# Reordering of the vector engine's per-pair work in the pipelined perceiver layer: first-layernorm statistics, quantised-FFN product and attention-output residual

A Trainium2 kernel in raw Bass, reviewed for correctness before it was run.

## The reference

~~~python
import numpy as np
import jax
import jax.numpy as jnp
def _softmax(x, axis=-1):
    return jax.nn.softmax(x, axis=axis)
def _gelu(x):
    return jax.nn.gelu(x, approximate=True)
def _silu(x):
    return jax.nn.silu(x)
def _sigmoid(x):
    return jax.nn.sigmoid(x)
def _layernorm(x, axis=-1, eps=1e-05):
    m = jnp.mean(x, axis=axis, keepdims=True)
    v = jnp.var(x, axis=axis, keepdims=True)
    return (x - m) / jnp.sqrt(v + eps)
def _scatter_add(tgt, idx, src, axis=0):
    return tgt.at[idx].add(src)
def _segment_sum(src, seg, n):
    return jax.ops.segment_sum(src, seg, n)
kernel_name = 'mk_perceiver_d1_seqx_r8_3b9205'
def setup_inputs(seed: int=0):
    np.random.seed(seed)
    _w = jnp.asarray
    def _rec_inputs():
        import jax
        import jax.numpy as jnp
        _rk = jax.random.key(seed)
        x = -0.0003929 + 0.9999 * jax.random.normal(jax.random.fold_in(_rk, 1), (32, 64, 512), jnp.float32)
        _lenS = 64 - jax.random.randint(jax.random.fold_in(_rk, 7), (32,), 0, max(1, 64 // 4) + 1, jnp.int32)
        _lenS2 = 128 - jax.random.randint(jax.random.fold_in(_rk, 8), (32,), 0, max(1, 128 // 4) + 1, jnp.int32)
        _ctx_4096P = jax.random.normal(jax.random.fold_in(_rk, 11), (32, 16, 512), jnp.float32)
        _ctx_4096c = jax.random.dirichlet(jax.random.fold_in(_rk, 511), 0.3 * jnp.ones((16,), jnp.float32), (32, 128))
        _ctx_4096t = jnp.einsum('bsk,bkd->bsd', _ctx_4096c, _ctx_4096P)
        _ctx_4096t = _ctx_4096t * jax.lax.rsqrt(jnp.mean(jnp.square(_ctx_4096t)) + 1e-12) * 0.953939
        ctx_4096 = 2.81802e-05 + 1.00001 * (_ctx_4096t + 0.3 * jax.random.normal(jax.random.fold_in(_rk, 611), (32, 128, 512), jnp.float32))
        return (x, ctx_4096)
    x, ctx_4096 = _rec_inputs()
    def _L0_xattn_setup():
        import jax, jax.numpy as jnp
        import numpy as np
        B, N, NKV = (2, 256, 256)
        E = 512
        H = 16
        HD = E // H
        LQ = E // 8
        LKV = E // 16
        key = jax.random.key(seed)
        ks = jax.random.split(key, 6)
        Q = jax.random.normal(ks[0], (B, N, E), dtype=jnp.float32)
        K = jax.random.normal(ks[1], (B, NKV, E), dtype=jnp.float32)
        Wq_d = jax.random.normal(ks[2], (E, LQ), dtype=jnp.float32) / np.sqrt(E)
        W_qk = jax.random.normal(ks[3], (LQ, H * LKV), dtype=jnp.float32) / np.sqrt(LQ)
        Wkv_d = jax.random.normal(ks[4], (E, LKV), dtype=jnp.float32) / np.sqrt(E)
        Wv_u = jax.random.normal(ks[5], (LKV, H * HD), dtype=jnp.float32) / np.sqrt(LKV)
        return {'Q': Q, 'K': K, 'Wq_d': Wq_d, 'W_qk': W_qk, 'Wkv_d': Wkv_d, 'Wv_u': Wv_u}
    _L0_xattn_all = _L0_xattn_setup()
    _L0_xattn_in = {k: v for k, v in _L0_xattn_all.items() if k in ('Wq_d', 'W_qk', 'Wkv_d', 'Wv_u')}
    del _L0_xattn_all
    def _L0_attn_setup():
        import jax, jax.numpy as jnp
        import numpy as np
        H = 512
        D = H // 4
        key = jax.random.key(seed)
        k1, k2, k3, k4, k5 = jax.random.split(key, 5)
        x = jax.random.normal(k1, (4, 512, H), dtype=jnp.float32)
        s_in = 1.0 / np.sqrt(H)
        Wqkv = jax.random.normal(k2, (H, 3 * D), dtype=jnp.float32) * s_in
        bqkv = jax.random.normal(k3, (3 * D,), dtype=jnp.float32) * 0.01
        Wo = jax.random.normal(k4, (D, H), dtype=jnp.float32) * (1.0 / np.sqrt(D))
        bo = jax.random.normal(k5, (H,), dtype=jnp.float32) * 0.01
        return {'x': x, 'Wqkv': Wqkv, 'bqkv': bqkv, 'Wo': Wo, 'bo': bo}
    _L0_attn_all = _L0_attn_setup()
    _L0_attn_in = {k: v for k, v in _L0_attn_all.items() if k in ('Wqkv', 'bqkv', 'Wo', 'bo')}
    del _L0_attn_all
    def _L0_ffn_setup():
        import jax, jax.numpy as jnp
        import numpy as np
        IN_FEATURES = 512
        OUT_FEATURES = 512
        BATCH, SEQ = (4, 512)
        def hadamard_matrix(size: int) -> np.ndarray:
            h = np.ones((1, 1), dtype=np.float32)
            block = np.array([[1.0, 1.0], [1.0, -1.0]], dtype=np.float32) / np.sqrt(2.0, dtype=np.float32)
            while h.shape[0] < size:
                h = np.kron(block, h).astype(np.float32)
            return h
        def quantize_activations_4bit(x):
            scale = jnp.clip(jax.lax.stop_gradient(jnp.max(jnp.abs(x), axis=-1, keepdims=True)), 1e-05, None) / 7.0
            q = jnp.clip(jnp.round(x / scale), -8.0, 7.0) * scale
            return x + jax.lax.stop_gradient(q - x)
        def ternary_quantize_ste(w):
            scale = jnp.clip(jax.lax.stop_gradient(jnp.mean(jnp.abs(w), axis=1, keepdims=True)), 1e-05, None)
            n = w / scale
            ternary = jnp.where(n > 0.5, 1.0, jnp.where(n < -0.5, -1.0, 0.0))
            q = ternary * scale
            return w + jax.lax.stop_gradient(q - w)
        key = jax.random.key(seed)
        kx, kw = jax.random.split(key)
        x = jax.random.normal(kx, (BATCH, SEQ, IN_FEATURES), dtype=jnp.float32)
        bound = 1.0 / np.sqrt(IN_FEATURES)
        weight = jax.random.uniform(kw, (OUT_FEATURES, IN_FEATURES), minval=-bound, maxval=bound, dtype=jnp.float32)
        hadamard = jnp.asarray(hadamard_matrix(IN_FEATURES))
        return {'x': x, 'weight': weight, 'hadamard': hadamard}
    _L0_ffn_all = _L0_ffn_setup()
    _L0_ffn_in = {k: v for k, v in _L0_ffn_all.items() if k in ('weight', 'hadamard')}
    del _L0_ffn_all
    return {'x': x, 'ctx_4096': ctx_4096, 'L0_xattn_Wq_d': _L0_xattn_in['Wq_d'], 'L0_xattn_W_qk': _L0_xattn_in['W_qk'], 'L0_xattn_Wkv_d': _L0_xattn_in['Wkv_d'], 'L0_xattn_Wv_u': _L0_xattn_in['Wv_u'], 'L0_attn_Wqkv': _L0_attn_in['Wqkv'], 'L0_attn_bqkv': _L0_attn_in['bqkv'], 'L0_attn_Wo': _L0_attn_in['Wo'], 'L0_attn_bo': _L0_attn_in['bo'], 'L0_ffn_weight': _L0_ffn_in['weight'], 'L0_ffn_hadamard': _L0_ffn_in['hadamard']}
def reference(x, ctx_4096, L0_xattn_Wq_d, L0_xattn_W_qk, L0_xattn_Wkv_d, L0_xattn_Wv_u, L0_attn_Wqkv, L0_attn_bqkv, L0_attn_Wo, L0_attn_bo, L0_ffn_weight, L0_ffn_hadamard):
    import jax
    import jax.numpy as jnp
    def _L0_xattn_ref(Q, K, Wq_d, W_qk, Wkv_d, Wv_u):
        import jax, jax.numpy as jnp
        import numpy as np
        B, N, NKV = (2, 256, 256)
        E = 512
        H = 16
        HD = E // H
        LQ = E // 8
        LKV = E // 16
        b, n, _ = Q.shape
        nkv = K.shape[1]
        C_q = Q @ Wq_d
        C_kv = K @ Wkv_d
        CqWqk = (C_q @ W_qk).reshape(b, n, H, LKV)
        scores = jnp.einsum('bnhl,bkl->bhnk', CqWqk, C_kv) / jnp.sqrt(jnp.asarray(LKV, dtype=Q.dtype))
        attn = jax.nn.softmax(scores, axis=-1)
        V_up = (C_kv @ Wv_u).reshape(b, nkv, H, HD)
        out = jnp.einsum('bhnk,bkhd->bnhd', attn, V_up)
        return out.reshape(b, n, H * HD)
    def _L0_attn_ref(x, Wqkv, bqkv, Wo, bo):
        import jax, jax.numpy as jnp
        import numpy as np
        H = 512
        D = H // 4
        B, S, C = x.shape
        d = C // 4
        qkv = jnp.einsum('bsc,cf->bsf', x, Wqkv) + bqkv
        qkv = qkv.reshape(B, S, 3, d)
        q, k, v = (qkv[:, :, 0], qkv[:, :, 1], qkv[:, :, 2])
        scale = 1.0 / jnp.sqrt(jnp.float32(d)).astype(x.dtype)
        attn = jnp.einsum('bqd,bkd->bqk', q, k) * scale
        attn = jax.nn.softmax(attn, axis=-1)
        out = jnp.einsum('bqk,bkd->bqd', attn, v)
        return jnp.einsum('bqd,dc->bqc', out, Wo) + bo
    def _L0_ffn_ref(x, weight, hadamard):
        import jax, jax.numpy as jnp
        import numpy as np
        IN_FEATURES = 512
        OUT_FEATURES = 512
        BATCH, SEQ = (4, 512)
        def hadamard_matrix(size: int) -> np.ndarray:
            h = np.ones((1, 1), dtype=np.float32)
            block = np.array([[1.0, 1.0], [1.0, -1.0]], dtype=np.float32) / np.sqrt(2.0, dtype=np.float32)
            while h.shape[0] < size:
                h = np.kron(block, h).astype(np.float32)
            return h
        def quantize_activations_4bit(x):
            scale = jnp.clip(jax.lax.stop_gradient(jnp.max(jnp.abs(x), axis=-1, keepdims=True)), 1e-05, None) / 7.0
            q = jnp.clip(jnp.round(x / scale), -8.0, 7.0) * scale
            return x + jax.lax.stop_gradient(q - x)
        def ternary_quantize_ste(w):
            scale = jnp.clip(jax.lax.stop_gradient(jnp.mean(jnp.abs(w), axis=1, keepdims=True)), 1e-05, None)
            n = w / scale
            ternary = jnp.where(n > 0.5, 1.0, jnp.where(n < -0.5, -1.0, 0.0))
            q = ternary * scale
            return w + jax.lax.stop_gradient(q - w)
        xh = x @ hadamard
        xq = quantize_activations_4bit(xh)
        wq = ternary_quantize_ste(weight)
        return jnp.einsum('bsd,od->bso', xq, wq)
    x = x + _L0_xattn_ref(_layernorm(x, axis=-1), ctx_4096, L0_xattn_Wq_d, L0_xattn_W_qk, L0_xattn_Wkv_d, L0_xattn_Wv_u)
    x = x + _L0_attn_ref(_layernorm(x, axis=-1), L0_attn_Wqkv, L0_attn_bqkv, L0_attn_Wo, L0_attn_bo)
    x = x + _L0_ffn_ref(_layernorm(x, axis=-1), L0_ffn_weight, L0_ffn_hadamard)
    return x
_drawn_inputs = setup_inputs
def setup_inputs(seed=0):
    import zlib
    import numpy as np
    out = dict(_drawn_inputs(seed))
    spreads = {}
    factors = {'L0_attn_bqkv': 3.173, 'L0_attn_bo': 3.387}
    for name, (base, spread) in spreads.items():
        noise = np.random.default_rng([zlib.crc32(name.encode()), seed]).standard_normal(out[name].shape)
        drawn = base * np.exp(spread * noise) if base else spread * noise
        out[name] = jnp.asarray(drawn.astype(out[name].dtype))
    for name, factor in factors.items():
        out[name] = (out[name] * factor).astype(out[name].dtype)
    return out
~~~

## The kernel before

This version passed the check below.

~~~python
from contextlib import ExitStack
import numpy as np
import concourse.bass as bass
from concourse import mybir
F32 = mybir.dt.float32
BF16 = mybir.dt.bfloat16
ALU = mybir.AluOpType
ACT = mybir.ActivationFunctionType
AX = mybir.AxisListType
P = 128
B, SQ, SKV, E = 32, 64, 128, 512
PAIRS = B // 2
EC = E // P
NH, LAT = 16, 32
LQ = E // 8
D2 = E // 4
EPS = 1e-5
ROUND = 1.5 * 2.0 ** 23
QMAX, QMIN, FLOOR = 7.0, -8.0, 1e-5
def perceiver_kernel(nc, x_rows, x_cols, ctx_cols, wq_d, w_qk, wkv_d, wv_u, wqkv, bqkv, wo, bo, weight, hadamard, out):
    with ExitStack() as ctx:
        def sb(name, shape, dt=F32):
            return ctx.enter_context(nc.sbuf_tensor(name, shape, dt))
        def sem(name):
            return ctx.enter_context(nc.semaphore(name))
        wq_raw = sb("wq_raw", [P, EC, LQ])
        wq_c = sb("wq_c", [P, EC, LQ])
        wkv_s = sb("wkv_s", [P, EC, LAT])
        wqk2 = sb("wqk2", [P, E])
        wv_bd = sb("wv_bd", [P, EC, P])
        wqkv_s = sb("wqkv_s", [P, EC, 3 * D2])
        b_qkv = sb("b_qkv", [P, 3])
        wo_s = sb("wo_s", [P, E])
        bo_row = sb("bo_row", [P, E])
        bv_wide = sb("bv_wide", [P, P])
        const_row = sb("const_row", [P, E])
        had_s = sb("had_s", [P, EC, E])
        w_rows = sb("w_rows", [P, EC, E])
        w_neg = sb("w_neg", [P, E])
        tern = sb("tern", [P, EC, E], BF16)
        tern_t = sb("tern_t", [P, EC, E], BF16)
        w_abs = sb("w_abs", [P, EC])
        w_scale = sb("w_scale", [P, EC])
        w_half = sb("w_half", [P, EC])
        w_nhalf = sb("w_nhalf", [P, EC])
        w_wide = sb("w_wide", [P, EC, P])
        scale_row = sb("scale_row", [P, E])
        ident = sb("ident", [P, P])
        ident_b = sb("ident_b", [P, P], BF16)
        fold = sb("fold", [P, LAT])
        fold4 = sb("fold4", [P, 4, LAT])
        mean_w = sb("mean_w", [P, P])
        power = sb("power", [P, 1])
        score_scale = sb("score_scale", [P, 1])
        xt = sb("xt", [P, 2, EC, P])
        ct = sb("ct", [P, 2, EC, 2 * SKV])
        xr = sb("xr", [P, 2, E])
        stat1 = sb("stat1", [P, 6])
        mv1 = sb("mv1", [P, 2])
        var1 = sb("var1", [P, 1])
        rstd1 = sb("rstd1", [P, 1])
        rstd1_d = sb("rstd1_d", [P, 2])
        cq = sb("cq", [P, P])
        ckv_p = sb("ckv_p", [P, 2 * SKV])
        ckv_t = sb("ckv_t", [P, 2, SKV])
        q_t = sb("q_t", [P, 2, EC, SQ])
        ckv_n = sb("ckv_n", [P, 2, 2, LAT])
        mx = sb("mx", [P, 2, 8])
        prob = sb("prob", [P, 2, 8, SKV])
        prob_t = sb("prob_t", [P, 2, 8, P])
        sum_a = sb("sum_a", [P, 2, 8])
        rsum = sb("rsum", [P, EC, 4])
        u_t = sb("u_t", [P, EC, P])
        xm = sb("xm", [P, NH, LAT])
        x2 = sb("x2", [P, E])
        stat2 = sb("stat2", [P, 6])
        mv2 = sb("mv2", [P, 2])
        aux2 = sb("aux2", [P, 2])
        rstd2 = sb("rstd2", [P, 1])
        x2n = sb("x2n", [P, E])
        x2b = sb("x2b", [P, E])
        x2t = sb("x2t", [P, EC, P])
        q2 = sb("q2", [P, P])
        k2 = sb("k2", [P, P])
        v2 = sb("v2", [P, P])
        mx2 = sb("mx2", [P, 1])
        s2s = sb("s2s", [P, SQ])
        p2 = sb("p2", [P, P])
        sum2 = sb("sum2", [P, 1])
        rsum2 = sb("rsum2", [P, 1])
        p2t = sb("p2t", [P, P])
        o2t = sb("o2t", [P, P])
        x3 = sb("x3", [P, 2, E])
        stat3 = sb("stat3", [P, 6])
        mv3 = sb("mv3", [P, 2])
        aux3 = sb("aux3", [P, 2])
        rstd3 = sb("rstd3", [P, 1])
        x3n = sb("x3n", [P, E])
        x3t = sb("x3t", [P, EC, P])
        amax = sb("amax", [P, 1])
        qscale = sb("qscale", [P, 1])
        qinv = sb("qinv", [P, 1])
        z = sb("z", [P, E])
        qi = sb("qi", [P, E], BF16)
        qi_t = sb("qi_t", [P, EC, P], BF16)
        prod = sb("prod", [P, E])
        res = sb("res", [P, 2, E])
        ps = ctx.enter_context(nc.psum_tensor("ps", [P, 8, 512], F32))
        W0, W1, W2, W3 = 4, 5, 6, 7
        qit_bank = ps[:, W3, :].bitcast(BF16)[:, 0:E]
        ld_w = {k: sem("ld_" + k) for k in ("wq", "wkv", "wqk", "wv", "wqkv", "b", "wo", "w", "had")}
        ld_xt = [sem(f"ld_xt{i}") for i in range(2)]
        ld_ct = [sem(f"ld_ct{i}") for i in range(2)]
        ld_xr = [sem(f"ld_xr{i}") for i in range(2)]
        res_free = [sem(f"res_free{i}") for i in range(2)]
        (consts_set, ident_set, zero_wv, mean_made, wq_ready, wabs_done, wscale_done, whalf_done, neg_done,
         tern_done, ternt_made, ternt_read, fold_made, wide_done, row_made, row_read, cb_made, const_ready, bvw_done) = [sem(n) for n in (
            "consts_set", "ident_set", "zero_wv", "mean_made", "wq_ready", "wabs_done", "wscale_done", "whalf_done",
            "neg_done", "tern_done", "ternt_made", "ternt_read", "fold_made", "wide_done", "row_made", "row_read", "cb_made",
            "const_ready", "bvw_done")]
        names = ("cq", "ckvp", "ckvt", "qt", "ckvn", "s", "u", "xo", "x2t", "qkv", "s2", "p2t", "o2t", "wo", "x3t",
                 "had", "qit", "int")
        made = {k: sem("made_" + k) for k in names}
        read = {k: sem("read_" + k) for k in names}
        pt_made, pt_read = sem("pt_made"), [sem("pt_read_act"), sem("pt_read_dve")]
        done = {k: sem("done_" + k) for k in (
            "stat1", "mv1", "var1", "rstd1", "rstd1d", "mx", "exp", "rsum", "xm", "stat2", "mv2", "aux2", "rstd2", "x2n",
            "x2b", "mx2", "s2s", "exp2", "rsum2", "stat3", "mv3", "aux3", "rstd3", "x3n", "amax", "qscale", "qinv", "z",
            "qi", "res")}
        def after(eng, s, pair, per=1):
            if isinstance(pair, int) and pair < 0:
                return
            eng.wait_ge(s, (pair + 1) * per)
        def pipeline(eng, body):
            body(0, 0, 0, True, False, False, False)
            body(1, 0, 1, True, True, False, False)
            body(2, 1, 0, True, True, True, False)
            body(3, 1, 1, True, True, True, True)
            with eng.Fori(2, PAIRS // 2) as j:
                body(j * 2, j, 0, True, True, True, True)
                body(j * 2 + 1, j, 1, True, True, True, True)
            body(PAIRS, PAIRS // 2, 0, False, True, True, True)
            body(PAIRS + 1, PAIRS // 2, 1, False, False, True, True)
            body(PAIRS + 2, PAIRS // 2 + 1, 0, False, False, False, True)
        def pt_copy(eng, copy, a, g):
            eng.wait_ge(pt_made, a * 4 + g + 1)
            after(eng, made["u"], a - 1)
            return copy(prob_t[:, g // 2, 4 * (g % 2):4 * (g % 2) + 4, :],
                        ps[:, g, :].rearrange("p (i t) -> p i t", i=4))
        block = ctx.enter_context(nc.Block())
        @block.sync
        def _(sp):
            def load(pair, par):
                after(sp, made["cq"], pair - 2)
                sp.dma_start(xt[:, par], x_cols[bass.ds(pair, 1)].rearrange("o p c t -> (o p) c t")).then_inc(ld_xt[par], 16)
                after(sp, made["ckvp"], pair - 2)
                sp.dma_start(ct[:, par], ctx_cols[bass.ds(pair, 1)].rearrange("o p c t -> (o p) c t")).then_inc(ld_ct[par], 16)
                after(sp, read["xo"], pair - 2)
                sp.dma_start(xr[:, par], x_rows[bass.ds(pair, 1)].rearrange("o p e -> (o p) e")).then_inc(ld_xr[par], 16)
            def store(pair, par):
                after(sp, done["res"], pair)
                sp.dma_start(out[bass.ds(pair, 1)].rearrange("o p e -> (o p) e"), res[:, par]).then_inc(res_free[par], 16)
            sp.dma_start(wq_raw[:], wq_d.rearrange("(c p) n -> p c n", p=P)).then_inc(ld_w["wq"], 16)
            sp.dma_start(wkv_s[:], wkv_d.rearrange("(c p) n -> p c n", p=P)).then_inc(ld_w["wkv"], 16)
            load(0, 0)
            for r in range(2):
                sp.dma_start(wqk2[64 * r:64 * r + 64, :], w_qk).then_inc(ld_w["wqk"], 16)
            sp.dma_start(w_rows[:], weight.rearrange("(c p) n -> p c n", p=P)).then_inc(ld_w["w"], 16)
            load(1, 1)
            sp.wait_ge(zero_wv, 1)
            for r in range(4):
                sp.dma_start(wv_bd[32 * r:32 * r + 32, :, 32 * r:32 * r + 32],
                             wv_u.rearrange("l (c r d) -> l c r d", c=EC, r=4)[:, :, r, :]).then_inc(ld_w["wv"], 16)
            for s in range(3):
                sp.dma_start(b_qkv[:, s:s + 1], bqkv.rearrange("(s p o) -> s p o", p=P, o=1)[s]).then_inc(ld_w["b"], 16)
            sp.dma_start(bo_row[:], bo.rearrange("(o n) -> o n", o=1).to_broadcast([P, E])).then_inc(ld_w["b"], 16)
            sp.dma_start(wo_s[:], wo).then_inc(ld_w["wo"], 16)
            sp.dma_start(wqkv_s[:], wqkv.rearrange("(c p) n -> p c n", p=P)).then_inc(ld_w["wqkv"], 16)
            sp.dma_start(had_s[:], hadamard.rearrange("(c p) n -> p c n", p=P)).then_inc(ld_w["had"], 16)
            load(2, 0)
            load(3, 1)
            with sp.Fori(2, PAIRS // 2) as j:
                load(j * 2, 0)
                store(j * 2 - 4, 0)
                load(j * 2 + 1, 1)
                store(j * 2 - 3, 1)
            for p in range(PAIRS - 4, PAIRS):
                store(p, p % 2)
            for par in range(2):
                sp.wait_ge(res_free[par], 16 * (1 + PAIRS // 2))
        @block.gpsimd
        def _(pool):
            nc.gpsimd.memset(mean_w[:], 1.0 / E).then_inc(consts_set, 1)
            nc.gpsimd.memset(power[:], -0.5).then_inc(consts_set, 1)
            nc.gpsimd.memset(score_scale[:], float(LAT) ** -0.5).then_inc(consts_set, 1)
            nc.gpsimd.memset(ident[:], 0.0).then_inc(ident_set, 1)
            nc.gpsimd.memset(ident_b[:], 0.0).then_inc(ident_set, 1)
            nc.gpsimd.memset(p2[:], 0.0).then_inc(consts_set, 1)
            pool.wait_ge(ident_set, 2)
            for m in (ident, ident_b):
                nc.gpsimd.affine_select(out=m[:], in_=m[:], compare_op=ALU.not_equal, fill=1.0, base=0,
                                        pattern=[[-1, P]], channel_multiplier=1).then_inc(ident_set, 1)
            nc.gpsimd.memset(wv_bd[:], 0.0).then_inc(zero_wv, 1)
            pool.wait_ge(consts_set, 4)
            for par in range(2):
                nc.gpsimd.memset(res[:, par, 0:1], 0.0).then_inc(res_free[par], 16)
            def body(n, k, par, has_n, has_n1, has_n2, has_n3):
                n1, n2, n3 = n - 1, n - 2, n - 3
                if has_n2:
                    after(pool, done["aux3"], n2)
                    after(pool, made["x3t"], n2 - 1)
                    nc.gpsimd.tensor_tensor(rstd3[:], aux3[:, 0:1], power[:], ALU.pow).then_inc(done["rstd3"], 1)
                    pool.wait_ge(consts_set, 4)
                    after(pool, done["rstd3"], n2)
                    nc.gpsimd.tensor_scalar(x3n[:], x3[:, par], aux3[:, 1:2], rstd3[:], ALU.add, ALU.mult)\
                        .then_inc(done["x3n"], 1)
                if has_n:
                    after(pool, done["var1"], n)
                    after(pool, done["rstd1d"], n - 1)
                    nc.gpsimd.tensor_tensor(rstd1[:], var1[:], power[:], ALU.pow).then_inc(done["rstd1"], 1)
                    after(pool, done["rstd1"], n)
                    after(pool, done["exp"], n - 1, 2)
                    for bb in range(2):
                        for half in range(2):
                            rows = slice(64 * bb, 64 * bb + 64)
                            last = nc.gpsimd.tensor_tensor(rstd1_d[64 * half:64 * half + 64, bb:bb + 1],
                                                           rstd1[rows, :], score_scale[rows, :], ALU.mult)
                    last.then_inc(done["rstd1d"], 1)
                    after(pool, done["rstd1d"], n)
                if has_n3:
                    after(pool, read["int"], n3)
                    pool.wait_ge(res_free[1 - par], (k - 1 if par == 0 else k) * 16)
                    nc.gpsimd.tensor_tensor(res[:, 1 - par], prod[:], x3[:, 1 - par], ALU.add).then_inc(done["res"], 1)
                if has_n1:
                    after(pool, done["aux2"], n1)
                    after(pool, made["x2t"], n1 - 1)
                    nc.gpsimd.tensor_tensor(rstd2[:], aux2[:, 0:1], power[:], ALU.pow).then_inc(done["rstd2"], 1)
                    pool.wait_ge(consts_set, 4)
                    after(pool, done["rstd2"], n1)
                    nc.gpsimd.tensor_scalar(x2n[:], x2[:], aux2[:, 1:2], rstd2[:], ALU.add, ALU.mult)\
                        .then_inc(done["x2n"], 1)
                    if isinstance(n1, int) and n1 == 0:
                        pool.wait_ge(const_ready, 1)
                    after(pool, read["wo"], n1 - 1)
                    nc.gpsimd.tensor_tensor(x2b[:], x2[:], const_row[:], ALU.add).then_inc(done["x2b"], 1)
            pipeline(pool, body)
        @block.scalar
        def _(act):
            def copy(dst, src):
                return nc.scalar.activation(dst, src, ACT.Copy)
            def exp_a(n, bb):
                act.wait_ge(read["s"], n * 2 + 1 + bb)
                for i in range(8):
                    last = nc.scalar.activation(prob[:, bb, i], prob[:, bb, i], ACT.Exp, scale=rstd1_d[:, bb:bb + 1],
                                                accum_out=sum_a[:, bb, i:i + 1])
                last.then_inc(done["exp"], 1)
            def body(n, k, par, has_n, has_n1, has_n2, has_n3):
                n1, n2 = n - 1, n - 2
                if has_n:
                    after(act, made["cq"], n)
                    after(act, made["qt"], n - 1)
                    copy(cq[:], ps[:, W2, 0:P]).then_inc(read["cq"], 1)
                if has_n1:
                    pt_copy(act, copy, n1, 0).then_inc(pt_read[0], 1)
                if has_n2:
                    after(act, done["s2s"], n2)
                    after(act, made["p2t"], n2 - 1)
                    after(act, done["rsum2"], n2 - 1)
                    for bb in range(2):
                        h = slice(64 * bb, 64 * bb + 64)
                        last = nc.scalar.activation(p2[h, h], s2s[h, :], ACT.Exp, scale=float(D2) ** -0.5,
                                                    accum_out=sum2[h, :])
                        last.then_inc(done["exp2"], 1)
                if has_n:
                    after(act, made["ckvp"], n)
                    after(act, made["ckvt"], n - 1)
                    copy(ckv_p[:], ps[:, W0, 0:2 * SKV]).then_inc(read["ckvp"], 1)
                if has_n1:
                    pt_copy(act, copy, n1, 2).then_inc(pt_read[0], 1)
                if has_n2:
                    after(act, made["p2t"], n2)
                    after(act, made["o2t"], n2 - 1)
                    copy(p2t[:], ps[:, W1, 0:P]).then_inc(read["p2t"], 1)
                if has_n:
                    after(act, made["ckvt"], n)
                    after(act, made["s"], n - 1, 2)
                    copy(ckv_t[:], ps[:, W0, 0:2 * SKV].rearrange("p (b k) -> p b k", b=2)).then_inc(read["ckvt"], 1)
                    after(act, made["qt"], n)
                    copy(q_t[:], ps[:, W2, :].rearrange("p (c b q) -> p b c q", c=EC, b=2)).then_inc(read["qt"], 1)
                if has_n2:
                    after(act, made["o2t"], n2)
                    after(act, made["wo"], n2 - 1)
                    copy(o2t[:], ps[:, W1, 0:P]).then_inc(read["o2t"], 1)
                if has_n:
                    act.wait_ge(ld_w["b"], 64)
                    after(act, made["ckvn"], n)
                    after(act, made["u"], n - 2)
                    copy(ckv_n[:, par], ps[:, W0, 0:2 * LAT].rearrange("p (b l) -> p b l", b=2))\
                        .then_inc(read["ckvn"], 1)
                if has_n1:
                    after(act, made["u"], n1)
                    after(act, made["xo"], n1 - 1)
                    copy(u_t[:], ps[:, W0, :].rearrange("p (c t) -> p c t", c=EC)).then_inc(read["u"], 1)
                if has_n2:
                    after(act, made["x3t"], n2)
                    after(act, made["had"], n2 - 1)
                    copy(x3t[:], ps[:, W1, :].rearrange("p (c t) -> p c t", c=EC)).then_inc(read["x3t"], 1)
                if has_n1:
                    after(act, made["x2t"], n1)
                    after(act, made["qkv"], n1 - 1)
                    copy(x2t[:], ps[:, W2, :].rearrange("p (c t) -> p c t", c=EC)).then_inc(read["x2t"], 1)
                if has_n:
                    after(act, done["rstd1d"], n)
                    after(act, done["rsum"], n1)
                    exp_a(n, 0)
                if has_n1:
                    after(act, made["qkv"], n1)
                    after(act, made["s2"], n1 - 1)
                    after(act, made["o2t"], n1 - 1)
                    nc.scalar.activation(q2[:], ps[:, W0, 0:P], ACT.Identity, bias=b_qkv[:, 0:1])
                    nc.scalar.activation(k2[:], ps[:, W0, P:2 * P], ACT.Identity, bias=b_qkv[:, 1:2])
                    copy(v2[:], ps[:, W0, 2 * P:3 * P]).then_inc(read["qkv"], 1)
                if has_n:
                    exp_a(n, 1)
            pipeline(act, body)
        @block.vector
        def _(dve):
            V = nc.vector
            dve.wait_ge(mean_made, 1)
            V.tensor_tensor(wq_c[:], wq_raw[:], ps[:, W0, 0:LQ].unsqueeze(1).to_broadcast([P, EC, LQ]),
                            ALU.subtract).then_inc(wq_ready, 1)
            dve.wait_ge(ident_set, 4)
            V.tensor_reduce(fold[:], ident[:].rearrange("p (r l) -> p l r", r=4), AX.X, ALU.add).then_inc(fold_made, 1)
            dve.wait_ge(fold_made, 1)
            V.tensor_copy(fold4[:], fold[:].unsqueeze(1).to_broadcast([P, 4, LAT])).then_inc(fold_made, 1)
            def ternary_scales():
                dve.wait_ge(ld_w["w"], 16)
                V.tensor_reduce(w_abs[:], w_rows[:], AX.X, ALU.add, apply_absolute_value=True).then_inc(wabs_done, 1)
                dve.wait_ge(wabs_done, 1)
                V.tensor_scalar(w_scale[:], w_abs[:], 1.0 / E, FLOOR, ALU.mult, ALU.max).then_inc(wscale_done, 1)
                dve.wait_ge(wscale_done, 1)
                V.tensor_scalar(w_half[:], w_scale[:], 0.5, None, ALU.mult)
                V.tensor_scalar(w_nhalf[:], w_scale[:], -0.5, None, ALU.mult).then_inc(whalf_done, 1)
                V.tensor_copy(w_wide[:], w_scale[:].unsqueeze(2).to_broadcast([P, EC, P])).then_inc(wide_done, 1)
            def ternary_weights():
                dve.wait_ge(whalf_done, 1)
                for c in range(EC):
                    if c:
                        dve.wait_ge(tern_done, c)
                    V.tensor_scalar(w_neg[:], w_rows[:, c, :], w_nhalf[:, c:c + 1], None, ALU.is_lt)\
                        .then_inc(neg_done, 1)
                    dve.wait_ge(neg_done, c + 1)
                    V.scalar_tensor_tensor(tern[:, c, :], w_rows[:, c, :], w_half[:, c:c + 1], w_neg[:], ALU.is_gt,
                                           ALU.subtract).then_inc(tern_done, 1)
            def set_tern_t(half):
                dve.wait_ge(ternt_made, half + 1)
                V.tensor_copy(tern_t[:, 2 * half:2 * half + 2, :],
                              ps[:, W1 if half == 0 else W3, :].bitcast(BF16).rearrange("p (c o) -> p c o", c=2))\
                    .then_inc(ternt_read, 1)
            def stats(src, stat, mv, aux, key, pair):
                V.bn_stats(stat[:], src).then_inc(done["stat" + key], 1)
                dve.wait_ge(ld_w["w"], 16)
                after(dve, done["stat" + key], pair)
                V.bn_aggr(mv[:], stat[:]).then_inc(done["mv" + key], 1)
                after(dve, done["mv" + key], pair)
                after(dve, done["x" + key + "n"], pair - 1)
                V.tensor_scalar(aux[:, 1:2], mv[:, 0:1], -1.0, None, ALU.mult)
                V.tensor_scalar(aux[:, 0:1], mv[:, 1:2], EPS, None, ALU.add).then_inc(done["aux" + key], 1)
            def body(n, k, par, has_n, has_n1, has_n2, has_n3):
                n1, n2, n3 = n - 1, n - 2, n - 3
                if has_n3:
                    after(dve, made["had"], n3)
                    V.tensor_reduce(amax[:], ps[:, W3, :], AX.X, ALU.max, apply_absolute_value=True)\
                        .then_inc(done["amax"], 1)
                    after(dve, done["amax"], n3)
                    after(dve, read["int"], n3 - 1)
                    V.tensor_scalar(qscale[:], amax[:], FLOOR, 1.0 / QMAX, ALU.max, ALU.mult)\
                        .then_inc(done["qscale"], 1)
                    after(dve, done["qscale"], n3)
                    V.reciprocal(qinv[:], qscale[:]).then_inc(done["qinv"], 1)
                    after(dve, done["qinv"], n3)
                    V.tensor_scalar(z[:], ps[:, W3, :], qinv[:], ROUND, ALU.mult, ALU.add).then_inc(read["had"], 1)
                    after(dve, read["had"], n3)
                    after(dve, made["qit"], n3 - 1)
                    V.tensor_scalar(qi[:], z[:], ROUND, QMAX, ALU.subtract, ALU.min).then_inc(done["qi"], 1)
                if has_n2:
                    after(dve, made["s2"], n2)
                    V.tensor_reduce(mx2[:], ps[:, W1, 0:SQ], AX.X, ALU.max).then_inc(done["mx2"], 1)
                    after(dve, done["mx2"], n2)
                    after(dve, done["exp2"], n2 - 1, 2)
                    V.tensor_scalar(s2s[:], ps[:, W1, 0:SQ], mx2[:], None, ALU.subtract).then_inc(done["s2s"], 1)
                if has_n1:
                    pt_copy(dve, V.tensor_copy, n1, 1).then_inc(pt_read[1], 1)
                if has_n3:
                    after(dve, made["qit"], n3)
                    after(dve, made["int"], n3 - 1)
                    V.tensor_scalar(qi_t[:], qit_bank.rearrange("p (c t) -> p c t", c=EC), QMIN, None, ALU.max)\
                        .then_inc(read["qit"], 1)
                if has_n1:
                    pt_copy(dve, V.tensor_copy, n1, 3).then_inc(pt_read[1], 1)
                    after(dve, done["exp"], n1, 2)
                    after(dve, done["xm"], n1 - 1)
                    for bb in range(2):
                        for half in range(2):
                            last = V.reciprocal(
                                rsum[64 * bb:64 * bb + 64, half::2, :],
                                sum_a[64 * half:64 * half + 64, bb, :].rearrange("p (r c) -> p c r", r=4))
                    last.then_inc(done["rsum"], 1)
                if has_n2:
                    after(dve, done["exp2"], n2, 2)
                    after(dve, read["wo"], n2 - 1)
                    V.reciprocal(rsum2[:], sum2[:]).then_inc(done["rsum2"], 1)
                    after(dve, made["wo"], n2)
                    after(dve, done["rsum2"], n2)
                    after(dve, done["x2b"], n2)
                    after(dve, done["res"], n2 - 2)
                    V.scalar_tensor_tensor(x3[:, par], ps[:, W1, :], rsum2[:], x2b[:], ALU.mult, ALU.add)\
                        .then_inc(read["wo"], 1)
                if has_n2:
                    after(dve, read["wo"], n2)
                    stats(x3[:, par], stat3, mv3, aux3, "3", n2)
                if has_n:
                    after(dve, made["cq"], n)
                    dve.wait_ge(ld_xr[par], (k + 1) * 16)
                    V.bn_stats(stat1[:], xr[:, par]).then_inc(done["stat1"], 1)
                    dve.wait_ge(ld_w["wq"], 16)
                    after(dve, done["stat1"], n)
                    V.bn_aggr(mv1[:], stat1[:]).then_inc(done["mv1"], 1)
                    after(dve, done["mv1"], n)
                    after(dve, done["rstd1"], n - 1)
                    V.tensor_scalar(var1[:], mv1[:, 1:2], EPS, None, ALU.add).then_inc(done["var1"], 1)
                if has_n3:
                    after(dve, made["int"], n3)
                    after(dve, done["res"], n3 - 1)
                    V.scalar_tensor_tensor(prod[:], ps[:, W3, :], qscale[:], scale_row[:], ALU.mult, ALU.mult)\
                        .then_inc(read["int"], 1)
                if has_n1:
                    after(dve, made["xo"], n1)
                    after(dve, done["x2b"], n1 - 1)
                    V.tensor_tensor(xm[:], ps[:, W2, :].rearrange("p (h d) -> p h d", h=NH),
                                    rsum[:].rearrange("p c (r o) -> p (c r) o", o=1).to_broadcast([P, NH, LAT]), ALU.mult)\
                        .then_inc(done["xm"], 1)
                    after(dve, done["xm"], n1)
                    V.tensor_tensor(x2[:], xm[:].rearrange("p h d -> p (h d)"), xr[:, 1 - par], ALU.add)\
                        .then_inc(read["xo"], 1)
                    after(dve, read["xo"], n1)
                    stats(x2[:], stat2, mv2, aux2, "2", n1)
                if isinstance(n, int) and n == 1:
                    dve.wait_ge(cb_made, 1)
                    V.tensor_tensor(const_row[:], ps[:, W3, :], bo_row[:], ALU.add).then_inc(const_ready, 1)
                    set_tern_t(0)
                def less_max(bb):
                    s_b = ps[:, 0:4, 256 * bb:256 * bb + 256].rearrange("p r (h k) -> p r h k", h=2)
                    V.tensor_reduce(mx[:, bb].rearrange("p (r h) -> p r h", r=4), s_b, AX.X, ALU.max)\
                        .then_inc(done["mx"], 1)
                    if bb == 0:
                        after(dve, pt_made, n - 1, 4)
                    dve.wait_ge(done["mx"], n * 2 + 1 + bb)
                    V.tensor_tensor(prob[:, bb].rearrange("p (r h) k -> p r h k", r=4), s_b,
                                    mx[:, bb].rearrange("p (r h o) -> p r h o", r=4, o=1)
                                    .to_broadcast([P, 4, 2, SKV]), ALU.subtract).then_inc(read["s"], 1)
                if isinstance(n, int) and n == 0:
                    ternary_scales()
                if has_n:
                    after(dve, made["s"], n, 2)
                    less_max(0)
                    less_max(1)
                if isinstance(n, int) and n == 0:
                    ternary_weights()
                    dve.wait_ge(ld_w["b"], 64)
                    V.tensor_copy(bv_wide[:], b_qkv[:, 2:3].to_broadcast([P, P])).then_inc(bvw_done, 1)
                if isinstance(n, int) and n == 1:
                    set_tern_t(1)
                    dve.wait_ge(row_made, 1)
                    V.tensor_copy(scale_row[:], ps[:, W1, :]).then_inc(row_read, 1)
            pipeline(dve, body)
        @block.tensor
        def _(pe):
            pe.wait_ge(consts_set, 4)
            pe.wait_ge(ld_w["wq"], 16)
            for c in range(EC):
                mm = pe.matmul(ps[:, W0, 0:LQ], mean_w[:], wq_raw[:, c, :], start=(c == 0), stop=(c == EC - 1))
            mm.then_inc(mean_made, 1)
            pe.wait_ge(ident_set, 4)
            pe.wait_ge(wq_ready, 1)
            for key, count in (("wkv", 1), ("wqk", 2)):
                pe.wait_ge(ld_w[key], 16 * count)
            pe.wait_ge(fold_made, 2)
            def ternary_transposed(half):
                pe.wait_ge(tern_done, EC)
                bank = ps[:, W1 if half == 0 else W3, :].bitcast(BF16)
                for c in range(2):
                    for o in range(EC):
                        mm = pe.transpose(bank[:, (EC * c + o) * P:(EC * c + o + 1) * P],
                                          tern[:, o, (2 * half + c) * P:(2 * half + c + 1) * P], ident_b[:])
                mm.then_inc(ternt_made, 1)
            def wide_rows_first():
                pe.wait_ge(bvw_done, 1)
                pe.wait_ge(ld_w["wo"], 16)
                pe.matmul(ps[:, W3, :], bv_wide[:], wo_s[:], start=True, stop=True).then_inc(cb_made, 1)
                ternary_transposed(0)
            def wide_rows_second():
                pe.wait_ge(const_ready, 1)
                ternary_transposed(1)
                pe.wait_ge(wide_done, 1)
                pe.wait_ge(ternt_read, 1)
                for o in range(EC):
                    mm = pe.matmul(ps[:, W1, o * P:(o + 1) * P], w_wide[:, o, :], ident[:], start=True, stop=True)
                mm.then_inc(row_made, 1)
            def body(n, k, par, has_n, has_n1, has_n2, has_n3):
                n1, n2, n3 = n - 1, n - 2, n - 3
                def scores(bb, h):
                    for r in range(4):
                        g = slice(32 * r, 32 * r + 32)
                        mm = pe.matmul(ps[:, r, 256 * bb + P * h:256 * bb + P * h + P],
                                       q_t[g, bb, 2 * h:2 * h + 2, :].rearrange("p c q -> p (c q)"),
                                       ckv_t[g, bb, :], start=True, stop=True)
                    if h:
                        mm.then_inc(made["s"], 1)
                def had(ch):
                    mm = pe.matmul(ps[:, W3, :], x3t[:, ch, :], had_s[:, ch, :], start=(ch == 0), stop=(ch == EC - 1))
                    if ch == EC - 1:
                        mm.then_inc(made["had"], 1)
                def weighted(bb):
                    for r in range(4):
                        mm = pe.matmul(ps[32 * r:32 * r + 32, W0, :].rearrange("p (c t) -> p c t", c=EC)
                                       [:, :, 64 * bb:64 * bb + 64],
                                       ckv_n[:, 1 - par, bb, :],
                                       prob_t[:, bb, 2 * r:2 * r + 2, :].rearrange("p i (h q) -> p (i h) q", h=2),
                                       start=True, stop=True)
                    if bb:
                        mm.then_inc(made["u"], 1)
                def integers(ch):
                    mm = pe.matmul(ps[:, W3, :], qi_t[:, ch, :], tern_t[:, ch, :], start=(ch == 0), stop=(ch == EC - 1))
                    if ch == EC - 1:
                        mm.then_inc(made["int"], 1)
                def transposed(g):
                    if g % 2 == 0:
                        pe.wait_ge(done["exp"], n1 * 2 + g // 2 + 1)
                    for i in range(4):
                        mm = pe.transpose(ps[:, g, i * P:(i + 1) * P], prob[:, g // 2, 4 * (g % 2) + i, :], ident[:])
                    mm.then_inc(pt_made, 1)
                if has_n:
                    pe.wait_ge(ld_xt[par], (k + 1) * 16)
                    after(pe, read["x2t"], n2)
                    if isinstance(n, int) and n == 1:
                        after(pe, read["qt"], n1)
                    for i in range(2):
                        for t in range(2):
                            ch = 2 * t + i
                            mm = pe.matmul(ps[64 * t:64 * t + 64, W2, 0:P], wq_c[:, ch, :], xt[:, par, ch, :],
                                           start=(i == 0), stop=(i == 1))
                    mm.then_inc(made["cq"], 1)
                if has_n1:
                    after(pe, read["s"], n1, 2)
                    transposed(0)
                    transposed(1)
                if has_n2:
                    after(pe, read["qkv"], n2)
                    after(pe, read["x3t"], n3)
                    if isinstance(n, int) and n == 2:
                        pe.wait_ge(row_read, 1)
                    for bb in range(2):
                        h = slice(64 * bb, 64 * bb + 64)
                        mm = pe.matmul(ps[h, W1, 0:SQ], q2[:, h], k2[:, h], start=True, stop=True)
                    mm.then_inc(made["s2"], 1)
                if has_n:
                    pe.wait_ge(ld_ct[par], (k + 1) * 16)
                    after(pe, read["qkv"], n2)
                    if isinstance(n, int) and n == 1:
                        after(pe, read["ckvn"], n1)
                    for ch in range(EC):
                        mm = pe.matmul(ps[32 * ch:32 * ch + 32, W0, 0:2 * SKV], wkv_s[:, ch, :], ct[:, par, ch, :],
                                       start=True, stop=True)
                    mm.then_inc(made["ckvp"], 1)
                if has_n1:
                    transposed(2)
                    transposed(3)
                if has_n3:
                    after(pe, done["qi"], n3)
                    for ch in range(EC):
                        mm = pe.transpose(qit_bank[:, ch * P:(ch + 1) * P], qi[:, ch * P:(ch + 1) * P], ident_b[:])
                    mm.then_inc(made["qit"], 1)
                if has_n:
                    after(pe, read["cq"], n)
                    for ch in range(EC):
                        mm = pe.matmul(ps[:, W2, ch * P:(ch + 1) * P], wqk2[:, ch * P:(ch + 1) * P], cq[:],
                                       start=True, stop=True)
                    mm.then_inc(made["qt"], 1)
                if has_n2:
                    after(pe, done["exp2"], n2, 2)
                    pe.transpose(ps[:, W1, 0:P], p2[:], ident[:]).then_inc(made["p2t"], 1)
                if has_n:
                    after(pe, read["ckvp"], n)
                    pe.matmul(ps[:, W0, 0:2 * SKV], fold4[:].rearrange("p r l -> p (r l)"), ckv_p[:], start=True,
                              stop=True).then_inc(made["ckvt"], 1)
                if has_n3:
                    after(pe, read["qit"], n3)
                    integers(0)
                    integers(1)
                if has_n2:
                    after(pe, read["p2t"], n2)
                    pe.matmul(ps[:, W1, 0:P], v2[:], p2t[:], start=True, stop=True).then_inc(made["o2t"], 1)
                if has_n3:
                    integers(2)
                    integers(3)
                if has_n:
                    pe.wait_ge(ident_set, 4)
                    after(pe, read["ckvt"], n)
                    for bb in range(2):
                        mm = pe.transpose(ps[:, W0, bb * LAT:(bb + 1) * LAT], ckv_t[0:LAT, bb, :], ident[0:LAT, 0:LAT])
                    mm.then_inc(made["ckvn"], 1)
                if has_n2:
                    after(pe, read["o2t"], n2)
                    pe.matmul(ps[:, W1, :], o2t[:], wo_s[:], start=True, stop=True).then_inc(made["wo"], 1)
                if has_n1:
                    after(pe, read["ckvn"], n if has_n else n1)
                    for bb in range(2):
                        for i in range(2):
                            pe.wait_ge(pt_read[i], n1 * 2 + bb + 1)
                        weighted(bb)
                if has_n:
                    after(pe, read["qt"], n)
                    for i in range(2):
                        after(pe, pt_read[i], n1, 2)
                    scores(0, 0)
                if has_n1:
                    after(pe, read["u"], n1)
                    if has_n:
                        after(pe, read["qt"], n)
                    if isinstance(n, int) and n == 1:
                        pe.wait_ge(ld_w["wv"], 64)
                    for ch in range(EC):
                        mm = pe.matmul(ps[:, W2, ch * P:(ch + 1) * P], u_t[:, ch, :], wv_bd[:, ch, :], start=True,
                                       stop=True)
                    mm.then_inc(made["xo"], 1)
                if has_n:
                    scores(0, 1)
                    scores(1, 0)
                if isinstance(n, int) and n == 1:
                    wide_rows_first()
                if has_n2:
                    after(pe, done["x3n"], n2)
                    after(pe, read["wo"], n2)
                    for ch in range(EC):
                        mm = pe.transpose(ps[:, W1, ch * P:(ch + 1) * P], x3n[:, ch * P:(ch + 1) * P], ident[:])
                    mm.then_inc(made["x3t"], 1)
                if has_n:
                    scores(1, 1)
                if has_n2:
                    after(pe, read["x3t"], n2)
                    after(pe, read["int"], n3)
                    if isinstance(n, int) and n == 2:
                        pe.wait_ge(ternt_read, 2)
                        pe.wait_ge(ld_w["had"], 16)
                    had(0)
                    had(1)
                if has_n1:
                    after(pe, done["x2n"], n1)
                    after(pe, read["xo"], n1)
                    for ch in range(EC):
                        mm = pe.transpose(ps[:, W2, ch * P:(ch + 1) * P], x2n[:, ch * P:(ch + 1) * P], ident[:])
                    mm.then_inc(made["x2t"], 1)
                if isinstance(n, int) and n == 1:
                    wide_rows_second()
                if has_n2:
                    had(2)
                    had(3)
                if has_n1:
                    after(pe, read["x2t"], n1)
                    after(pe, read["u"], n1)
                    if isinstance(n, int) and n == 1:
                        pe.wait_ge(ld_w["wqkv"], 16)
                    for s in range(3):
                        for ch in range(EC):
                            w, xc = wqkv_s[:, ch, s * P:(s + 1) * P], x2t[:, ch, :]
                            mm = pe.matmul(ps[:, W0, s * P:(s + 1) * P], w if s < 2 else xc, xc if s < 2 else w,
                                           start=(ch == 0), stop=(ch == EC - 1))
                    mm.then_inc(made["qkv"], 1)
            pipeline(pe, body)
def kernel(x, ctx_4096, L0_xattn_Wq_d, L0_xattn_W_qk, L0_xattn_Wkv_d, L0_xattn_Wv_u, L0_attn_Wqkv, L0_attn_bqkv,
           L0_attn_Wo, L0_attn_bo, L0_ffn_weight, L0_ffn_hadamard):
    import concourse.bacc as bacc
    from concourse.bass_utils import run_bass_kernel_spmd
    x = np.asarray(x)
    cx = np.asarray(ctx_4096)
    x_rows = np.ascontiguousarray(x.reshape(PAIRS, P, E))
    x_cols = np.ascontiguousarray(x.reshape(PAIRS, P, EC, P).transpose(0, 3, 2, 1))
    ctx_cols = np.ascontiguousarray(cx.reshape(PAIRS, 2 * SKV, EC, P).transpose(0, 3, 2, 1))
    named = [("x_rows", x_rows), ("x_cols", x_cols), ("ctx_cols", ctx_cols), ("wq_d", L0_xattn_Wq_d),
             ("w_qk", L0_xattn_W_qk), ("wkv_d", L0_xattn_Wkv_d), ("wv_u", L0_xattn_Wv_u), ("wqkv", L0_attn_Wqkv),
             ("bqkv", L0_attn_bqkv), ("wo", L0_attn_Wo), ("bo", L0_attn_bo), ("weight", L0_ffn_weight),
             ("hadamard", L0_ffn_hadamard)]
    nc = bacc.Bacc("TRN2", target_bir_lowering=False, num_devices=1)
    arrays, args = {}, []
    for name, a in named:
        a = np.ascontiguousarray(a)
        arrays[name] = a
        args.append(nc.dram_tensor(name, a.shape, mybir.dt.from_np(a.dtype), kind="ExternalInput").ap())
    args.append(nc.dram_tensor("y", (PAIRS, P, E), F32, kind="ExternalOutput").ap())
    perceiver_kernel(nc, *args)
    r = run_bass_kernel_spmd(nc, [arrays], core_ids=[0])
    return r.results[0]["y"].reshape(B, SQ, E)
~~~

## The change

The vector engine's share of one pipeline trip is rearranged while every instruction and its waits stay the same. The first-layernorm statistics of the incoming pair move up to just after the first probability copy, so GpSimd and ScalarE can get `rstd1_d` sooner. The FFN product `prod` moves ahead of the second residual `x3`, because TensorE finishes the integer matmul before the `wo` matmul. This should release bank `W3` sooner and shorten VectorE's stalls.

~~~diff
--- before.py
+++ after.py
@@ -390,36 +390,8 @@
                     after(dve, done["exp2"], n2 - 1, 2)
                     V.tensor_scalar(s2s[:], ps[:, W1, 0:SQ], mx2[:], None, ALU.subtract).then_inc(done["s2s"], 1)
                 if has_n1:
                     pt_copy(dve, V.tensor_copy, n1, 1).then_inc(pt_read[1], 1)
-                if has_n3:
-                    after(dve, made["qit"], n3)
-                    after(dve, made["int"], n3 - 1)
-                    V.tensor_scalar(qi_t[:], qit_bank.rearrange("p (c t) -> p c t", c=EC), QMIN, None, ALU.max)\
-                        .then_inc(read["qit"], 1)
-                if has_n1:
-                    pt_copy(dve, V.tensor_copy, n1, 3).then_inc(pt_read[1], 1)
-                    after(dve, done["exp"], n1, 2)
-                    after(dve, done["xm"], n1 - 1)
-                    for bb in range(2):
-                        for half in range(2):
-                            last = V.reciprocal(
-                                rsum[64 * bb:64 * bb + 64, half::2, :],
-                                sum_a[64 * half:64 * half + 64, bb, :].rearrange("p (r c) -> p c r", r=4))
-                    last.then_inc(done["rsum"], 1)
-                if has_n2:
-                    after(dve, done["exp2"], n2, 2)
-                    after(dve, read["wo"], n2 - 1)
-                    V.reciprocal(rsum2[:], sum2[:]).then_inc(done["rsum2"], 1)
-                    after(dve, made["wo"], n2)
-                    after(dve, done["rsum2"], n2)
-                    after(dve, done["x2b"], n2)
-                    after(dve, done["res"], n2 - 2)
-                    V.scalar_tensor_tensor(x3[:, par], ps[:, W1, :], rsum2[:], x2b[:], ALU.mult, ALU.add)\
-                        .then_inc(read["wo"], 1)
-                if has_n2:
-                    after(dve, read["wo"], n2)
-                    stats(x3[:, par], stat3, mv3, aux3, "3", n2)
                 if has_n:
                     after(dve, made["cq"], n)
                     dve.wait_ge(ld_xr[par], (k + 1) * 16)
                     V.bn_stats(stat1[:], xr[:, par]).then_inc(done["stat1"], 1)
@@ -429,12 +401,41 @@
                     after(dve, done["mv1"], n)
                     after(dve, done["rstd1"], n - 1)
                     V.tensor_scalar(var1[:], mv1[:, 1:2], EPS, None, ALU.add).then_inc(done["var1"], 1)
                 if has_n3:
+                    after(dve, made["qit"], n3)
+                    after(dve, made["int"], n3 - 1)
+                    V.tensor_scalar(qi_t[:], qit_bank.rearrange("p (c t) -> p c t", c=EC), QMIN, None, ALU.max)\
+                        .then_inc(read["qit"], 1)
+                if has_n1:
+                    pt_copy(dve, V.tensor_copy, n1, 3).then_inc(pt_read[1], 1)
+                    after(dve, done["exp"], n1, 2)
+                    after(dve, done["xm"], n1 - 1)
+                    for bb in range(2):
+                        for half in range(2):
+                            last = V.reciprocal(
+                                rsum[64 * bb:64 * bb + 64, half::2, :],
+                                sum_a[64 * half:64 * half + 64, bb, :].rearrange("p (r c) -> p c r", r=4))
+                    last.then_inc(done["rsum"], 1)
+                if has_n2:
+                    after(dve, done["exp2"], n2, 2)
+                    after(dve, read["wo"], n2 - 1)
+                    V.reciprocal(rsum2[:], sum2[:]).then_inc(done["rsum2"], 1)
+                if has_n3:
                     after(dve, made["int"], n3)
                     after(dve, done["res"], n3 - 1)
                     V.scalar_tensor_tensor(prod[:], ps[:, W3, :], qscale[:], scale_row[:], ALU.mult, ALU.mult)\
                         .then_inc(read["int"], 1)
+                if has_n2:
+                    after(dve, made["wo"], n2)
+                    after(dve, done["rsum2"], n2)
+                    after(dve, done["x2b"], n2)
+                    after(dve, done["res"], n2 - 2)
+                    V.scalar_tensor_tensor(x3[:, par], ps[:, W1, :], rsum2[:], x2b[:], ALU.mult, ALU.add)\
+                        .then_inc(read["wo"], 1)
+                if has_n2:
+                    after(dve, read["wo"], n2)
+                    stats(x3[:, par], stat3, mv3, aux3, "3", n2)
                 if has_n1:
                     after(dve, made["xo"], n1)
                     after(dve, done["x2b"], n1 - 1)
                     V.tensor_tensor(xm[:], ps[:, W2, :].rearrange("p (h d) -> p h d", h=NH),
~~~

## The check

The check is the build for the chip, then a run in the instruction-level simulator with its race detector on. The run must end, and the outputs must be finite and agree with the reference within bounds. The ways it can end:

A. it passes
B. a data race: two accesses to the same memory (SBUF, PSUM or DRAM) that nothing orders, a PSUM bank conflict among them
C. a semaphore race: a wait that different increments can meet, or an increment or clear that is not ordered with a wait and can change what the wait sees
D. deadlock or hang: instructions wait on each other for ever, whether the build finds the cycle, the simulator stops, or the run times out
E. NaN or inf turns up in an output or on the way
F. wrong values: finite, but they differ from the reference by more than the check allows
G. a read of memory that was never written or still holds another tile's data, or an access out of bounds
H. the build refuses the kernel: no space, an operand or instruction that the hardware rules do not allow, or a check of the builder such as low-precision accumulation
I. the chip stops the program with an error

## The review, before the run

The new VectorE order in one trip is: quantise (n3), `mx2`/`s2s` (n2), `pt_copy` 1, `stat1`/`mv1`/`var1` (n), `qi_t`, `pt_copy` 3, `rsum`, `rsum2`, `prod` (n3), `x3` with `stats3` (n2), then `xm`/`x2` onwards. The instructions and increments per trip are unchanged, so all semaphore totals stay the same. Two questions remain: can an earlier wait close a cycle, and did an old position supply an ordering that no explicit wait states?

**Deadlock, statistics block.** It waits for `made["cq"]` n, `ld_xr[par]` and `done["rstd1"]` n-1.
- `cq` is the first thing TensorE does in trip n. It needs `ld_xt` and `read["x2t"]` n-2 (in trip 1 `read["qt"]` of pair 0 instead), which ScalarE gives in trip n-1.
- `xr` for pair n needs `read["xo"]` n-2, from VectorE's trip n-1. The sync queue must also be past store n-5, whose `res` comes from GpSimd's trip n-2.
- `rstd1` n-1 is in GpSimd's trip n-1, behind `aux3` n-3, also VectorE's trip n-1.

No wait points forward.

**Deadlock, `prod` before `x3`.** TensorE issues `integers(0..1)`, `o2t`, `integers(2..3)`, `ckvn`, `wo`, so `made["int"]` n3 precedes `made["wo"]` n2.
- Reaching it takes `read["qit"]`, `exp2`, `read["ckvp"]` and `read["p2t"]`. All come from VectorE work still ahead of `prod`, or from ScalarE work that does not need `x3`.
- `done["res"]` n3-1 is pair n-4, done in GpSimd's trip n-1.
- GpSimd's trip n waits for `aux3` n2 before it reaches `res` n3, but VectorE does not need that `res` until trip n+1.

**Hidden ordering on `mv1`.** This place deserves the least trust. `bn_aggr(mv1)` of pair n+1 overwrites what `var1` of pair n read, and no wait in the block names `done["var1"]`.
- Formerly the wait `after(dve, done["exp"], n1, 2)` ahead of `rsum` covered it; that wait now comes later.
- `pt_copy` 1 still precedes the block, waiting for `pt_made` ≥ 4·n1+2.
- TensorE's `transposed(0)` waits for `done["exp"]` ≥ 2·n1+1. ScalarE starts that exp after `done["rstd1d"]` n1, which follows `rstd1`, which waits for `var1` n1.

The chain is closed. With pair 0 in trip 1: `pt_made` ≥ 2, `exp` ≥ 1, `rstd1d` ≥ 1, `var1` ≥ 1.

**Other tiles in the statistics block.** `stat1` is safe because VectorE waited for `done["mv1"]`. `var1` is safe through `rstd1` n-1. `xr[par]` is reloaded only after `read["xo"]`, and the `bn_stats` read is behind `done["stat1"]`.

**An earlier `var1` seen by others.** GpSimd's `rstd1_d` write waits for `done["exp"]` n-1, twice per pair. ScalarE's exp waits explicitly for `done["rsum"]` n1, so `sum_a` does not rely on `var1` having followed `rsum`.

**`prod`, `W3` and `qscale`.** `prod` reads `W3` after `made["int"]`. `had` rewrites the bank only after `read["int"]` n3. `qscale` is rewritten behind `read["int"]` n3-1. `prod` itself is rewritten after `done["res"]`. GpSimd's `res` n3 reads `x3[:, 1 - par]`, written a trip earlier and already ordered by the `aux3` wait for that pair. `scale_row` is ordered by `row_read`, then `s2`.

**`x3`, `W1`, `x2b`, `rsum2`.** The write waits for `wo`, `rsum2`, `x2b` and `res` n2-2. `x3t` waits for `x3n` and `read["wo"]`; `x2b` waits for `read["wo"]`. All remain explicit. `stats` for "3" still directly follows `x3`.

**PSUM banks.** `prod` touches `W3`, `x3` touches `W1`, and the moved statistics touch SBUF only. No new pair of engines meets in a bank.

**Edges of the pipeline.** Trips 0 to 2 have no `prod`. Trip 16 has no statistics, 17 runs n2 and n3 work, and 18 runs only n3 work. The guards match each half of the split blocks.

**Numerics and build.** Operands, shapes and dtypes are unchanged, and the swapped blocks share no tile, so values are the same.

Chances: A 93%, B 3%, C 0.5%, D 2%, E 0.3%, F 0.5%, G 0.3%, H 0.3%, I 0.1%.

Forecast: A.

## The result

The version failed with a data race.

~~~text
RaceCondition: Single-core race (core 0)
READ(rsum) without proper synchronization with prior op WRITE(rsum) which is DVE instruction #30, but this READ is only synchronized with DVE instructions through #29.
Prior Instruction I-851 : DVE Reciprocal wait:S[done_exp]>=2 out=[dt.float32@rsum_set:[[16, 64], [8, 2], [1, 4]]] in=[dt.float32@sum_a_set:[[16, 64], [1, 2], [2, 4]]] 
Current Instruction I-856 : DVE TensorTensor wait:S[made_xo]>=1 out=[dt.float32@xm_set:[[512, 128], [1, 512]]] in=[dt.float32@ps_set+3072:[[4096, 128], [1, 512]], dt.float32@rsum_set:[[16, 128], [1, 16], [0, 32]]] op=AluOpType.mult  update:S[done_xm]++1
~~~

## The repair

A later version passed the same check. Against the failing version:

~~~diff
--- before.py
+++ after.py
@@ -438,6 +438,7 @@
                 if has_n1:
                     after(dve, made["xo"], n1)
                     after(dve, done["x2b"], n1 - 1)
+                    after(dve, done["rsum"], n1)
                     V.tensor_tensor(xm[:], ps[:, W2, :].rearrange("p (h d) -> p h d", h=NH),
                                     rsum[:].rearrange("p c (r o) -> p (c r) o", o=1).to_broadcast([P, NH, LAT]), ALU.mult)\
                         .then_inc(done["xm"], 1)
~~~

## Why

The racing pair is the reciprocals that write `rsum` and the `xm` multiply that reads it, both on VectorE. Before the multiply, the failing version has only these two waits:

`after(dve, made["xo"], n1)`
`after(dve, done["x2b"], n1 - 1)`

The last of the reciprocals does raise `done["rsum"]`, but on VectorE nothing waits for it. Only ScalarE does, before `exp_a(n, 0)`.

**Which trip.** The tool prints `made_xo>=1` and `done_exp>=2`. With `after` waiting for `(pair + 1) * per`, both give n1 = 0, so n = 1. That is `body(1, 0, 1, True, True, False, False)`, the only call with `has_n1` set and `has_n2` clear.

**What ordered the pair before.** In the old order of trip 1, the statistics of pair 1 stood between the reciprocals and `xm`. `bn_stats` raised `done["stat1"]`, and `after(dve, done["stat1"], n)` then waited for that increment. So did the waits on `done["mv1"]`. These increments come from VectorE instructions later than the reciprocals, so waiting for them also covered the reciprocals. The change moved the block to before `pt_copy` 3. In trip 1 nothing took its place, because the `rsum2`, `prod`, `x3` and `stats` "3" parts are all guarded off. The wait on `done["x2b"]` has pair -1 and is skipped.

**What is left is `made["xo"]`.** TensorE's `xo` follows `read["u"]`, which follows `weighted`, which waits for `pt_read[1]` up to 2. That increment belongs to `pt_copy` 3, the instruction just before the first reciprocal.

The count agrees with the tool, starting at 1:
- 3 set-up instructions.
- In trip 0: 3 statistics, 5 ternary scales, 4 in `less_max`, 8 ternary weights and 1 `bv_wide`, which makes 24.
- In trip 1: `pt_copy` 1 is 25, the statistics are 26 to 28, `pt_copy` 3 is 29 and the first reciprocal is 30.

This is "DVE instruction #30 ... only synchronized with DVE instructions through #29". The printed write has no offset, which fits bb = 0, half = 0.

**Other trips.** From trip 2 to trip 16, `rsum2` follows the `rsum` reciprocals, and `after(dve, done["rsum2"], n2)` stands before `x3` and so before `xm`. By the same reasoning those trips are covered. The failing run stopped at the first report and does not show them.

**The repair.** The single added line `after(dve, done["rsum"], n1)` waits for the increment on the last of the four reciprocals. In trip 1 it asks for 1 and gets 1, and later trips gain one per trip. The increment is earlier in the same queue, so the wait adds no cycle. It is a cure: it states the true dependency in every trip, and is redundant where `rsum2` already covers it. The repaired version keeps the whole reordering and passes, so the early statistics, the early `prod` and the later `x3` needed no wait of their own to pass this check.

The evidence does not show whether the failing version would have produced wrong values.

## On a chip

An unordered read of this kind can do harm: the Trainium skill's page "VectorE: DVE Perf Modes" reports stale reads measured on trn2 between two consecutive VectorE instructions with no semaphore, and the fourth reciprocal is directly followed by `xm` in trip 1. In this code `xm` also waits for `made["xo"]`, which needs `weighted`, a ScalarE copy and a matmul after `pt_copy` 3, so the reciprocals have probably landed by then. The same page's model would also hold `xm` until the earlier VectorE instructions have finished, because the fourth reciprocal starts at partition 64 and `xm` at partition 0. Neither the timing nor that model is a guarantee, and no chip run is shown.

## The review in hindsight

The review asked the right question, whether "an old position supply an ordering that no explicit wait states". It answered that for the tiles of the moved blocks, chiefly `mv1`, and for `sum_a` as ScalarE writes it. It did not ask what the statistics block's own waits had been ordering for the VectorE instructions around it. `rsum` got no line as a tile; its increment is named only in ScalarE's wait on `done["rsum"]`, which does nothing for VectorE's read.

The step "the swapped blocks share no tile, so values are the same" is true of the tiles, and nothing shown contradicts it about the values, but having no common tile does not mean that blocks may swap freely. The statistics block shares no tile with `rsum` or `xm`, yet its wait on `done["stat1"]` was what ordered them in trip 1.

The edge check, "The guards match each half of the split blocks", listed trips 0 to 2 only as having no `prod`. Writing out trip 1 with `has_n2` and `has_n3` false would have put the four reciprocals directly before `xm`. The remaining wait, `made["xo"]`, then leads back only to `pt_copy` 3.

Case B was given 3%.

## What to carry to other kernels

When a block with waits on its own engine's semaphores is moved, list every write and later read on that engine that it used to stand between, even where the block touches none of those tiles. Its waits may have been the only thing ordering them.

In a software pipeline, do this for each start and end trip with the guards filled in, because the cover in the steady trips may come from a part that is switched off there. A same-engine read after a write is best given a wait on the writer's own increment.
